# A change to a kernel

A Trainium2 kernel in Tile for eight cores. Each change is traced through the code before it is run; then its result is given, and at the end why.

## The inputs

From the reference program:

~~~python
kernel_name = 'mk_adj_resnorm_d4_adj_r2_037baf'
~~~

The reference program's inputs, by name, type and shape, before any split over the cores:

~~~text
x: bfloat16 [4096, 128]
adj: bfloat16 [4096, 4096]
L0_gnn_d_list: bfloat16 [3, 4096]
L0_gnn_weight: bfloat16 [128, 128]
L0_gnn_filt: bfloat16 [3, 4096]
L0_gnn_bias: bfloat16 [128]
L1_gnn_t: bfloat16 [1]
L1_gnn_alpha: bfloat16 [1]
L1_gnn_W: bfloat16 [128, 128]
L1_gnn_b: bfloat16 [128]
L2_gnn_W1: bfloat16 [128, 128]
L2_gnn_b1: bfloat16 [128]
L2_gnn_W2: bfloat16 [128, 128]
L2_gnn_b2: bfloat16 [128]
L3_gnn_W: bfloat16 [128, 256]
L3_gnn_b: bfloat16 [128]
~~~

## The kernel

This version passes the check below.

~~~python
import concourse.bass as bass
from concourse import mybir
BF = mybir.dt.bfloat16
F32 = mybir.dt.float32
U32 = mybir.dt.uint32
U16 = mybir.dt.uint16
ALU = mybir.AluOpType
AF = mybir.ActivationFunctionType
AX = mybir.AxisListType
C8 = ("core_a", "core_b", "hbm")
G8 = [list(range(8))]
NB = 4
R = 8
def input_shard_spec():
    return {
        "adj": (C8, None),
        "L0_gnn_d_list": (None, C8),
        "L0_gnn_filt": (None, C8),
    }
def kernel(tc, ins, outs):
    nc = tc.nc
    out = outs[0]
    V, S, T, P = nc.vector, nc.scalar, nc.tensor, nc.gpsimd
    with (
        tc.sbuf_pool(name="const", bufs=1) as cp,
        tc.sbuf_pool(name="work", bufs=4) as wp,
        tc.psum_pool(name="ps", bufs=4) as pp,
        tc.psum_pool(name="acc", bufs=2) as ap,
        tc.manual_schedule(),
    ):
        S.preload_act_table_set("natural_log_exp_and_others")
        def ps(shape, dt=F32):
            return pp.tile(shape, dt, name="ps", tag="ps")
        def accA(shape, dt=F32):
            return ap.tile(shape, dt, name="accA", tag="accA")
        def accB(shape, dt=F32):
            return ap.tile(shape, dt, name="accB", tag="accB")
        def acc4():
            return [accA([128, 128]), accA([128, 128]), accB([128, 128]), accB([128, 128])]
        def const(name, shape, dt=BF):
            return cp.tile(shape, dt, name=name)
        A = const("A", [128, R, NB, 512])
        adj = ins["adj"][:, :].rearrange("(p b) c -> p b c", b=NB)
        X0 = const("X0", [128, R, NB, 128])
        xsrc = ins["x"][:, :].rearrange("(r p b) f -> p r b f", r=R, b=NB)
        def load_a(r):
            nc.sync.dma_start(out=A[:, r], in_=adj[:, :, r * 512:(r + 1) * 512])
        def load_x(c):
            nc.sync.dma_start(out=X0[:, 2 * c:2 * c + 2], in_=xsrc[:, 2 * c:2 * c + 2])
        def load(name, shape, src):
            t = const(name, shape)
            nc.sync.dma_start(out=t[:], in_=src)
            return t
        for c in range(3):
            load_a(2 * c)
            load_x(c)
            load_a(2 * c + 1)
        load_a(6)
        load_x(3)
        W0 = load("W0", [128, 128], ins["L0_gnn_weight"][:, :])
        dl = load("dl", [128, 3, NB], ins["L0_gnn_d_list"][:, :].rearrange("k (p b) -> p k b", b=NB))
        fl = load("fl", [128, 3, NB], ins["L0_gnn_filt"][:, :].rearrange("k (p b) -> p k b", b=NB))
        alc = load("alc", [128, 1], ins["L1_gnn_alpha"][:].partition_broadcast(128))
        load_a(7)
        W1 = load("W1", [128, 128], ins["L1_gnn_W"][:, :])
        W3 = load("W3", [128, 256], ins["L3_gnn_W"][:, :])
        B0 = load("B0", [128, 128], ins["L0_gnn_bias"][:].partition_broadcast(128))
        W2a = load("W2a", [128, 128], ins["L2_gnn_W1"][:, :])
        W2b = load("W2b", [128, 128], ins["L2_gnn_W2"][:, :])
        b1r = load("b1r", [1, 128], ins["L2_gnn_b1"][:].rearrange("(o p) -> o p", o=1))
        B1 = load("B1", [128, 128], ins["L1_gnn_b"][:].partition_broadcast(128))
        B2 = load("B2", [128, 128], ins["L2_gnn_b2"][:].partition_broadcast(128))
        B3 = load("B3", [128, 128], ins["L3_gnn_b"][:].partition_broadcast(128))
        pid = nc.sync.partition_id()
        xloc = load("xloc", [128, NB, 128], ins["x"][bass.ds(pid * 512, 512), :].rearrange("(p b) f -> p b f", b=NB))
        warm = const("warm", [128, 512])
        V.memset(warm[:], 0.0)
        identf = const("identf", [128, 128], F32)
        P.memset(identf[:], 0.0)
        P.affine_select(out=identf[:], in_=identf[:], compare_op=ALU.not_equal, fill=1.0, base=0,
                        pattern=[[-1, 128]], channel_multiplier=1)
        ident = const("ident", [128, 128])
        V.tensor_copy(ident[:], identf[:])
        ones_f = const("ones_f", [128, 1], F32)
        V.memset(ones_f[:], 1.0)
        onesr = const("onesr", [1, 128])
        V.memset(onesr[:], 1.0)
        avg = const("avg", [128, 128])
        V.memset(avg[:], 2.0 ** -7)
        eps = const("eps", [128, 1], F32)
        V.memset(eps[:], 1e-5)
        for _ in range(8):
            wps = ps([128, 512])
            T.matmul(wps[:], warm[:, 0:128], warm[:], start=True, stop=True)
        XV, X1, X2, X3, ZG = ([const(f"{n}{b}", [128, R, 128]) for b in range(NB)] for n in ("XV", "X1", "X2", "X3", "ZG"))
        XR = [const(f"XR{b}", [128, R, 129]) for b in range(NB)]
        RA = const("RA", [128, 2, R, 128])
        XF = [const(f"XF{h}", [128, R, 2, 128]) for h in range(2)]
        stat = [const(f"stat{b}", [128, 128]) for b in range(NB)]
        P.memset(RA[:], -0.5)
        hp = const("hp", [128, NB, 4, 32])
        P.memset(hp[:], 0.0)
        P.memset(hp[:, :, :, 4:7], -0.5)
        masks = const("masks", [128, 3, 4], U32)
        for i, m in enumerate((0xFFF, 0x3F8, 0xC07)):
            P.memset(masks[:, i], m)
        iop = const("iop", [128, 1], F32)
        P.iota(iop[:], pattern=[[0, 1]], base=0, channel_multiplier=8, allow_small_or_imprecise_dtypes=True)
        ioh = const("ioh", [128, 4, 8], F32)
        P.iota(ioh[:], pattern=[[1024, 4], [1, 8]], base=0, channel_multiplier=0, allow_small_or_imprecise_dtypes=True)
        every = XV + X1 + X2 + X3 + ZG + XR + XF + [RA]
        AT = const("AT", [128, 32, 512])
        with tc.collective(replica_groups=G8, shared_outs=[t[:] for t in every], sems=7 * NB + 2 * NB) as cc:
            pool_sems = list(cc.sems)
            def send(dst, src, pat="R p f -> S p R f"):
                s = pool_sems.pop()
                cc.remote_dma_broadcast_einops(dst, src, remote_sem=s, repeat=pat)
                cc.wait_inc(s, 16, acquire=[dst])
            def wave(phases, step, extra=()):
                todo = []
                for p in phases:
                    for b in range(NB):
                        todo.append((p[1] + b * (p[2] if len(p) > 2 else step), len(todo), p[0], (b,)))
                for f, t in extra:
                    todo.append((t, len(todo), f, ()))
                for _, _, f, a in sorted(todo, key=lambda x: x[:2]):
                    f(*a)
            def keep_warm(n):
                wps = ps([128, 512])
                for _ in range(n):
                    T.matmul(wps[:], warm[:, 0:128], warm[:], start=True, stop=True)
            rsp = const("rsp", [128, NB, 4], F32)
            acc0 = accA([128, 512])
            def mm0(r):
                for jb in range(NB):
                    T.matmul(acc0[:], X0[:, r, jb], AT[:, r * 4 + jb, :],
                             start=(r == 0 and jb == 0), stop=(r == 7 and jb == 3))
            sc3 = const("sc3", [128, 3, NB], F32)
            scl = const("scl", [128, NB], F32)
            al = const("al", [128, 1], F32)
            oma = const("oma", [128, 1], F32)
            for r in range(R):
                for hb in range(2):
                    tp = ps([128, 2, 4, 128], BF)
                    for q in range(2):
                        for b in range(NB):
                            T.transpose(tp[:, q, b], A[:, r, b, bass.ds(2 * hb + q, 128, step=4)], ident[:])
                    dst = AT[:, r * 4 + 2 * hb:r * 4 + 2 * hb + 2, :]
                    src = tp[:].rearrange("p q b c -> p q (b c)")
                    V.tensor_copy(dst, src)
                if r > 0:
                    mm0(r - 1)
                if r % 2:
                    c = r // 2
                    for b in (1, 2, 3):
                        junk = wp.tile([128, 2, 512], BF, name="junk")
                        S.activation(junk[:], A[:, 2 * c:2 * c + 2, b], AF.Copy, accum_out=rsp[:, b, c:c + 1])
                    junk = wp.tile([128, 2, 512], BF, name="junk")
                    V.tensor_scalar(junk[:], A[:, 2 * c:2 * c + 2, 0], 1.0, 0.0, op0=ALU.mult, op1=ALU.add,
                                    accum_out=rsp[:, 0, c:c + 1])
            mm0(7)
            V.tensor_mul(sc3[:], dl[:], dl[:])
            V.tensor_mul(sc3[:], sc3[:], fl[:])
            V.tensor_add(scl[:], sc3[:, 0], sc3[:, 1])
            V.tensor_add(scl[:], scl[:], sc3[:, 2])
            v = const("v", [128, NB, 128])
            uT0 = const("uT0", [128, NB, 128])
            v_ps = {}
            def w0(b):
                S.copy(uT0[:, b], acc0[:, b * 128:(b + 1) * 128])
                v_ps[b] = ps([128, 128])
                T.matmul(v_ps[b][:], uT0[:, b], W0[:], start=True, stop=True)
            def w0v(b):
                V.tensor_scalar_mul(v[:, b], v_ps[b][:], scl[:, b:b + 1])
                send(XV[b][:], v[:, b])
            wave([(w0, 0), (w0v, 0.3)], 0.2)
            keep_warm(5)
            rs = const("rs", [128, NB], F32)
            V.reduce_sum(rs[:], rsp[:], axis=AX.X)
            V.tensor_copy(al[:], alc[:])
            V.tensor_scalar(oma[:], al[:], -1.0, 1.0, op0=ALU.mult, op1=ALU.add)
            lnr = const("lnr", [128, NB], F32)
            S.activation(lnr[:], rs[:], AF.Ln)
            dcol = const("dcol", [128, 3, NB], F32)
            dd = dcol[:, 0]
            S.activation(dd, lnr[:], AF.Exp, scale=-0.5)
            hln = const("hln", [128, NB], F32)
            nhln = const("nhln", [128, NB], F32)
            V.tensor_scalar_mul(hln[:], lnr[:], 0.5)
            V.tensor_scalar_mul(nhln[:], lnr[:], -0.5)
            deg = const("deg", [128, NB], F32)
            V.tensor_scalar(deg[:], rs[:], al[:, 0:1], oma[:, 0:1], op0=ALU.mult, op1=ALU.add)
            dz = const("dz", [128, NB], F32)
            V.tensor_single_scalar(dz[:], deg[:], 0.0, op=ALU.is_equal)
            ndz = const("ndz", [128, NB], F32)
            V.tensor_scalar(ndz[:], dz[:], -1.0, 1.0, op0=ALU.mult, op1=ALU.add)
            V.tensor_add(deg[:], deg[:], dz[:])
            ideg = const("ideg", [128, NB], F32)
            V.reciprocal(ideg[:], deg[:])
            V.tensor_mul(ideg[:], ideg[:], ndz[:])
            V.tensor_scalar_mul(dcol[:, 1], ideg[:], al[:, 0:1])
            V.tensor_scalar_mul(dcol[:, 2], ideg[:], oma[:, 0:1])
            WT1 = const("WT1", [128, 128])
            W3T = const("W3T", [128, 2, 128])
            dB = const("dB", [128, 3, 512], F32)
            def prep_w():
                pt = ps([128, 128], BF)
                T.transpose(pt[:], W1[:], ident[:])
                S.copy(WT1[:], pt[:])
                pt = ps([128, 2, 128], BF)
                for h in range(2):
                    T.transpose(pt[:, h], W3[:, h * 128:(h + 1) * 128], ident[:])
                S.copy(W3T[:], pt[:])
            def prep_rows(i):
                pdb = ps([128, 512])
                for b in range(NB):
                    T.matmul(pdb[:, b * 128:(b + 1) * 128], dcol[:, i, b:b + 1].broadcast_to([128, 128]), identf[:],
                             start=True, stop=True)
                S.copy(dB[:, i], pdb[:])
            E = []
            for k in range(2):
                for h in range(2):
                    e = A[:, 4 * k + 2 * h:4 * k + 2 * h + 2].rearrange("p r b c -> p (r b c)").bitcast(F32)
                    P.iota(e.bitcast(U32), pattern=[[1024, 2], [1, 8], [8, 128]], base=h * 2048, channel_multiplier=0)
                    E.append(e)
            class Norm:
                def stats(self, t):
                    self.t = t
                    self.st = wp.tile([128, 6], F32, name="st")
                    V.bn_stats(self.st[:], t)
                def rstd(self, bias=None):
                    self.mv = wp.tile([128, 2], F32, name="mv")
                    V.bn_aggr(self.mv[:], self.st[:])
                    rl = wp.tile([128, 1], F32, name="rl")
                    S.activation(rl[:], self.mv[:, 1:2], AF.Ln, bias=eps[:, 0:1])
                    if bias is not None:
                        self.rx = wp.tile([128, 1], F32, name="rx")
                        S.activation(self.rx[:], rl[:], AF.Exp, scale=-0.5, bias=bias)
                    self.rr = wp.tile([128, 1], F32, name="rr")
                    S.activation(self.rr[:], rl[:], AF.Exp, scale=-0.5)
                def apply(self, out_, scale=None, eng=V):
                    scale = self.rr if scale is None else scale
                    eng.tensor_scalar(out_, self.t, self.mv[:, 0:1], scale[:, 0:1], op0=ALU.subtract, op1=ALU.mult)
            def mm_t(acc_, Xc, jb):
                for r in range(R):
                    for b in range(NB):
                        T.matmul(acc_[b][:], Xc[jb][:, r], AT[:, r * 4 + jb, b * 128:(b + 1) * 128],
                                 start=(jb == 0 and r == 0), stop=False)
            def mm_t_last(acc_, Xc, b):
                for r in range(R):
                    T.matmul(acc_[b][:], Xc[3][:, r], AT[:, r * 4 + 3, b * 128:(b + 1) * 128],
                             start=False, stop=(r == R - 1))
            x1 = const("x1", [128, NB, 128])
            x1s = const("x1s", [128, NB, 128])
            nrm = {}
            prep_w()
            acc1 = acc4()
            for b in range(NB):
                T.matmul(acc1[b][:], ident[:], xloc[:, b], start=True, stop=False)
                T.matmul(acc1[b][:], avg[:], B0[:], start=False, stop=False)
            for jb in range(NB - 1):
                for r in range(R):
                    for b in range(NB):
                        T.matmul(acc1[b][:], AT[:, r * 4 + jb, b * 128:(b + 1) * 128], XV[jb][:, r],
                                 start=False, stop=False)
                if jb == 0:
                    prep_rows(2)
                    prep_rows(1)
                    prep_rows(0)
            def s1_mm(b):
                for r in range(R):
                    T.matmul(acc1[b][:], AT[:, r * 4 + 3, b * 128:(b + 1) * 128], XV[3][:, r],
                             start=False, stop=(r == R - 1))
            def s1_stats(b):
                nrm[b] = Norm()
                nrm[b].stats(acc1[b][:])
            def s1_rstd(b):
                nrm[b].rstd()
            def s1_out(b):
                nrm[b].apply(x1[:, b])
                send(X1[b][:], x1[:, b])
            wave([(s1_mm, 0, 0.5), (s1_stats, 0.75), (s1_rstd, 1.1), (s1_out, 1.85)], 0.6)
            keep_warm(5)
            x2 = const("x2", [128, NB, 128])
            xd = const("xd", [128, NB, 128])
            acc2 = acc4()
            mm_t(acc2, X1, 0)
            for b in range(NB):
                pt = ps([128, 128], BF)
                T.transpose(pt[:], x1[:, b], ident[:])
                V.tensor_mul(x1s[:, b], pt[:], dB[:, 2, b * 128:(b + 1) * 128])
            mm_t(acc2, X1, 1)
            mm_t(acc2, X1, 2)
            uTs, pss, ts_ = {}, {}, {}
            def s2_u(b):
                uTs[b] = wp.tile([128, 128], BF, name="uT")
                V.tensor_mul(uTs[b][:], acc2[b][:], dB[:, 1, b * 128:(b + 1) * 128])
                pss[b] = ps([128, 128])
                T.matmul(pss[b][:], avg[:], B1[:], start=True, stop=False)
                T.matmul(pss[b][:], x1s[:, b], WT1[:], start=False, stop=False)
            def s2_w(b):
                T.matmul(pss[b][:], uTs[b][:], WT1[:], start=False, stop=True)
            def s2_t(b):
                ts_[b] = wp.tile([128, 128], F32, name="t")
                V.scalar_tensor_tensor(ts_[b][:], pss[b][:], 0.0, x1[:, b], op0=ALU.max, op1=ALU.add)
            def t_stats(b):
                nrm[b] = Norm()
                nrm[b].stats(ts_[b][:])
            def s2_rstd(b):
                nrm[b].rstd(bias=nhln[:, b:b + 1])
            def s2_out(b):
                nrm[b].apply(xd[:, b], nrm[b].rx)
                send(X2[b][:], xd[:, b])
            wave([(lambda b: mm_t_last(acc2, X1, b), 0, 0.5), (s2_u, 0.7), (s2_w, 1.0), (s2_t, 1.4), (t_stats, 1.75), (s2_rstd, 2.1),
                  (s2_out, 2.85)], 0.93)
            keep_warm(5)
            for b in range(NB):
                nrm[b].apply(x2[:, b], eng=P)
            xd_d = nc.dram_tensor("xd_d", [4096, 128], BF)
            xd_v = xd_d[:, :].rearrange("(b p r) f -> b p r f", b=NB, r=R)
            for b in range(NB):
                nc.sync.dma_start(out=xd_v[b], in_=X2[b][:])
            acc3 = acc4()
            for jb in range(NB - 1):
                mm_t(acc3, X2, jb)
            zT = const("zT", [128, NB, 128])
            x2b = const("x2b", [128, NB, 128], F32)
            for b in range(NB):
                P.tensor_add(x2b[:, b], x2[:, b], B2[:])
            def s3_u(b):
                uTs[b] = wp.tile([128, 128], BF, name="uT")
                V.tensor_mul(uTs[b][:], acc3[b][:], dB[:, 0, b * 128:(b + 1) * 128])
            zbs = {}
            def s3_w(b):
                pss[b] = ps([128, 256])
                T.matmul(pss[b][:, 0:128], b1r[:], onesr[:], start=True, stop=False)
                T.matmul(pss[b][:, 0:128], W2a[:], uTs[b][:], start=False, stop=True)
            def s3_zb(b):
                zbs[b] = wp.tile([128, 128], F32, name="zb")
                S.copy(zbs[b][:], pss[b][:, 0:128])
            def s3_z(b):
                V.scalar_tensor_tensor(zT[:, b], pss[b][:, 0:128], 0.1, zbs[b][:], op0=ALU.mult, op1=ALU.max)
                send(ZG[b][:], zT[:, b])
            def s3_sq(b):
                zbs[b] = wp.tile([128, 128], F32, name="zsq")
                S.activation(zbs[b][:], zT[:, b], AF.Square)
            def s3_psq(b):
                T.matmul(pss[b][:, 128:129], zbs[b][:], ones_f[:], start=True, stop=True)
            r1s = {}
            def s3_h1(b):
                q = pss[b][:, 128:129].broadcast_to([128, 4])
                V.tensor_copy(hp[:, b, :, 0], q)
                V.tensor_scalar(hp[:, b, :, 3], q, 2.0 ** -22, 1e-10, op0=ALU.mult, op1=ALU.add)
            def s3_h2(b):
                r1s[b] = wp.tile([128, 4], F32, name="r1")
                V.tensor_sub(r1s[b][:], pss[b][:, 128:129].broadcast_to([128, 4]), hp[:, b, :, 0])
            def s3_h3(b):
                V.tensor_copy(hp[:, b, :, 1], r1s[b][:])
            def s3_h4(b):
                V.tensor_sub(hp[:, b, :, 2], r1s[b][:], hp[:, b, :, 1])
            def s3_tr(b):
                T.transpose(pss[b][:, 192:256].bitcast(BF), hp[:, b].rearrange("p g j -> p (g j)"), ident[:])
            def s3_ra(b):
                S.copy(stat[b][:], pss[b][:, 192:256].bitcast(BF))
                for rh in range(2):
                    g = 2 * (b % 2) + rh
                    send(RA[32 * g + 4:32 * g + 7, b // 2], stat[b][0:3])
            order = [(0, 0), (1, 0), (0, 1), (1, 1), (2, 0), (2, 1), (3, 0), (3, 1)]
            gs = {}
            def dist_z(s):
                b, h = order[s]
                gs[s] = g = [accB([128, 512]) if (2 * s + c // 2) % 3 == 2 else ps([128, 512]) for c in range(4)]
                if s > 1:
                    T.matmul(g[0][:], warm[:, 0:128], warm[:], start=True, stop=True)
                for c in range(4):
                    jb, rh = 2 * h + c // 2, c % 2
                    T.matmul(g[c][:], zT[:, b], ZG[jb][:, 4 * rh:4 * rh + 4].rearrange("p r f -> p (r f)"),
                             start=True, stop=False)
            def dist_n(s):
                b, h = order[s]
                e = E[(b % 2) * 2 + h]
                eh = e.bitcast(BF).rearrange("p (c two) -> p c two", two=2)
                g = gs[s]
                for c in range(4):
                    k, rh = 32 * c, c % 2
                    T.matmul(g[c][:], stat[b][k:k + 32],
                             RA[k:k + 32, h, 4 * rh:4 * rh + 4].rearrange("p r f -> p (r f)"),
                             start=False, stop=True, tile_position=(k, 0))
                for c in range(4):
                    S.copy(eh[:, c * 512:(c + 1) * 512, 1], g[c][:])
            def dist(s):
                dist_z(s)
                dist_n(s)
            def warm_a():
                wps = accA([128, 512])
                T.matmul(wps[:], warm[:, 0:128], warm[:], start=True, stop=True)
            wave([(lambda b: mm_t_last(acc3, X2, b), 0, 0.5), (s3_u, 0.7), (s3_w, 1.0), (s3_zb, 1.3), (s3_z, 1.55), (s3_sq, 1.85),
                  (s3_psq, 2.1), (s3_h1, 2.4), (s3_h2, 2.65), (s3_h3, 2.85), (s3_h4, 3.05), (s3_tr, 3.25), (s3_ra, 3.5)], 0.6,
                 extra=[(warm_a, 2.75), (warm_a, 3.1), (warm_a, 3.4), (warm_a, 3.75), (warm_a, 4.0), (warm_a, 4.5)])
            bits = const("bits", [128, NB, 3, 4], U32)
            Sk = const("Sk", [128, NB, 4], F32)
            d2 = const("d2", [128, NB], F32)
            xl = const("xl", [128, NB, 129])
            lob = const("lob", [128, NB, 4])
            hif = const("hif", [128, NB, 4], F32)
            oht = const("oht", [128, NB, 4, 128])
            cand = const("cand", [128, NB, 24], F32)
            top = const("top", [128, NB, 8], F32)
            gat = {}
            lps, ws = {}, {}
            rr24 = const("rr24", [128, 3, 8])
            acc5 = [accA([128, 2, 128]) for _ in range(2)]
            def biggest(s):
                b, h = order[s]
                e = E[(b % 2) * 2 + h]
                for half in range(2 if s in (0, 7) else 1):
                    w = 1024 if s in (0, 7) else 2048
                    n = ncand[b]
                    V.max(cand[:, b, n:n + 8], e[:, half * w:(half + 1) * w])
                    ncand[b] += 8
            ncand = [0] * NB
            def merge(b):
                last = b == NB - 1
                V.max(top[:, b], cand[:, b, 0:ncand[b]])
                ws[b] = wp.tile([128, 4], F32, name="w")
                V.tensor_scalar(ws[b][:], top[:, b, 0:4], -2.0, 1e-10, op0=ALU.mult, op1=ALU.max)
                V.tensor_tensor(bits[:, b], top[:, b, 0:4].bitcast(U32).unsqueeze(1).broadcast_to([128, 3, 4]), masks[:],
                                op=ALU.bitwise_and)
                if last:
                    V.tensor_copy(lob[:, b], bits[:, b, 1])
                else:
                    S.copy(lob[:, b], bits[:, b, 1])
                S.copy(hif[:, b], bits[:, b, 2])
            def chain(b):
                last = b == NB - 1
                w = ws[b]
                S.activation(w[:], w[:], AF.Ln)
                S.activation(w[:], w[:], AF.Exp, scale=0.5)
                ss = wp.tile([128, 1], F32, name="ss")
                S.activation(Sk[:, b], w[:], AF.Exp, scale=-0.5, accum_out=ss[:])
                S.activation(ss[:], ss[:], AF.Ln, bias=rs[:, b:b + 1])
                S.activation(d2[:, b:b + 1], ss[:], AF.Exp, scale=-0.5)
                S.activation(xl[:, b, 128:129], ss[:], AF.Exp, scale=-0.5, bias=hln[:, b:b + 1])
                if last:
                    V.tensor_scalar_mul(xl[:, b, 0:128], x2[:, b], d2[:, b:b + 1])
                else:
                    S.activation(xl[:, b, 0:128], x2[:, b], AF.Copy, scale=d2[:, b:b + 1])
                for k in range(4):
                    if k == (1 if b > 1 else 3):
                        send(XR[b][:], xl[:, b])
                    gat[b, k] = const(f"gt{b}{k}", [128, 128])
                    P.indirect_dma_start(gat[b, k][:], None, xd_d[:, :],
                                         bass.IndirectOffsetOnAxis(ap=bits[:, b, 0, k:k + 1], axis=0))
            def spread(b):
                lps[b] = ps([128, 512])
                for k in range(4):
                    T.matmul(lps[b][:, k * 128:(k + 1) * 128], lob[:, b, k:k + 1].broadcast_to([128, 128]), ident[:],
                             start=True, stop=True)
                if b < NB - 1:
                    lbs = wp.tile([128, 512], BF, name="lbs")
                    S.copy(lbs[:], lps[b][:])
                    lps[b] = lbs
            def onehot(b):
                V.tensor_scalar(oht[:, b].rearrange("p k i -> p (k i)"), lps[b][:], iop[:, 0:1], None, op0=ALU.is_equal)
            def mm5(jb):
                for r in range(R):
                    for h in range(2):
                        T.matmul(acc5[h][:].rearrange("p q i -> p (q i)"), XR[jb][:, r, 0:128],
                                 AT[:, r * 4 + jb, h * 256:(h + 1) * 256], start=(jb == 0 and r == 0), stop=False)
            for s in range(3):
                dist(s)
            biggest(0)
            dist(3)
            biggest(1)
            dist(4)
            biggest(2)
            merge(0)
            chain(0)
            dist(5)
            biggest(3)
            dist(6)
            merge(1)
            spread(0)
            chain(1)
            biggest(4)
            dist(7)
            spread(1)
            mm5(0)
            biggest(5)
            merge(2)
            chain(2)
            mm5(1)
            biggest(6)
            spread(2)
            mm5(2)
            S.copy(rr24[:, 0], XR[0][:, :, 128])
            S.copy(rr24[:, 1], XR[1][:, :, 128])
            S.copy(rr24[:, 2], XR[2][:, :, 128])
            biggest(7)
            merge(3)
            for b in range(3):
                onehot(b)
            spread(3)
            keep_warm(2)
            onehot(3)
            chain(3)
            M = const("M", [128, 16, 32], F32)
            V.tensor_tensor(M[:], ioh[:].rearrange("p b r -> p (b r)").unsqueeze(1).broadcast_to([128, 16, 32]),
                            hif[:].rearrange("p b k -> p (b k)").unsqueeze(2).broadcast_to([128, 16, 32]), op=ALU.is_equal)
            ohp = accB([128, 16, 24])
            prod = const("prod", [128, 16, 24], F32)
            wlate = const("wlate", [128, 16, 9], F32)
            wgt = const("wgt", [128, 16], F32)
            for n in range(16):
                T.matmul(ohp[:, n], oht[:, n // 4, n % 4], rr24[:].rearrange("p b r -> p (b r)"), start=True, stop=True)
            keep_warm(4)
            V.tensor_mul(prod[:], ohp[:], M[:, :, 0:24])
            V.reduce_sum(wlate[:, :, 8], prod[:], axis=AX.X)
            ohl = accB([128, 16, 8])
            for n in range(16):
                T.matmul(ohl[:, n], oht[:, n // 4, n % 4], XR[3][:, :, 128], start=True, stop=True)
            V.tensor_mul(wlate[:, :, 0:8], ohl[:], M[:, :, 24:32])
            V.reduce_sum(wgt[:], wlate[:], axis=AX.X)
            V.tensor_mul(wgt[:], wgt[:], Sk[:].rearrange("p b k -> p (b k)"))
            x3 = const("x3", [128, NB, 128])
            x3T = const("x3T", [128, NB, 128])
            for h in range(2):
                for r in range(R):
                    T.matmul(acc5[h][:].rearrange("p q i -> p (q i)"), XR[3][:, r, 0:128],
                             AT[:, r * 4 + 3, h * 256:(h + 1) * 256], start=False, stop=False)
            def s5_near(b):
                h, q = b // 2, b % 2
                for k in range(4):
                    dg = wp.tile([128, 128], BF, name="dg", tag=f"dg{k}")
                    if k == 3:
                        S.activation(dg[:], ident[:], AF.Copy, scale=wgt[:, 4 * b + k:4 * b + k + 1])
                    else:
                        V.tensor_scalar_mul(dg[:], ident[:], wgt[:, 4 * b + k:4 * b + k + 1])
                    T.matmul(acc5[h][:, q], gat[b, k][:], dg[:], start=False, stop=(q == 1 and k == 3))
            def s5_u(b):
                uTs[b] = wp.tile([128, 128], BF, name="uT")
                S.copy(uTs[b][:], acc5[b // 2][:, b % 2])
            def s5_w(b):
                pss[b] = ps([128, 128])
                T.matmul(pss[b][:], uTs[b][:], W2b[:], start=True, stop=True)
            def s5_t(b):
                ts_[b] = wp.tile([128, 128], F32, name="t")
                V.scalar_tensor_tensor(ts_[b][:], pss[b][:], d2[:, b:b + 1], x2b[:, b], op0=ALU.mult, op1=ALU.add)
            def s5_out(b):
                nrm[b].apply(x3[:, b])
                send(X3[b][:], x3[:, b])
            for b in range(NB):
                s5_near(b)
            wave([(s5_u, 0, 0.2), (s5_w, 0.3, 0.2), (s5_t, 0.7), (t_stats, 1.1), (s1_rstd, 1.45), (s5_out, 2.2)], 0.8)
            keep_warm(5)
            x4 = const("x4", [128, NB, 128])
            outv = out[:, :].rearrange("(r p h q) f -> h p r q f", r=R, h=2, q=2)
            acc6 = acc4()
            mm_t(acc6, X3, 0)
            for b in range(NB):
                pt = ps([128, 128], BF)
                T.transpose(pt[:], x3[:, b], ident[:])
                S.copy(x3T[:, b], pt[:])
            mm_t(acc6, X3, 1)
            mm_t(acc6, X3, 2)
            def s6_u(b):
                uTs[b] = wp.tile([128, 128], BF, name="uT")
                S.copy(uTs[b][:], acc6[b][:])
                pss[b] = ps([128, 128])
                T.matmul(pss[b][:], avg[:], B3[:], start=True, stop=False)
                T.matmul(pss[b][:], x3T[:, b], W3T[:, 0], start=False, stop=False)
            def s6_w(b):
                T.matmul(pss[b][:], uTs[b][:], W3T[:, 1], start=False, stop=True)
            def s6_t(b):
                ts_[b] = wp.tile([128, 128], F32, name="t")
                V.scalar_tensor_tensor(ts_[b][:], pss[b][:], 0.0, x3[:, b], op0=ALU.max, op1=ALU.add)
            def s6_out(b):
                h, q = b // 2, b % 2
                nrm[b].apply(x4[:, b])
                send(XF[h][:, :, q], x4[:, b])
                if b == 1:
                    nc.sync.dma_start(out=outv[0], in_=XF[0][:])
                elif b == 3:
                    nc.sync.dma_start(out=outv[1], in_=XF[1][:])
            wave([(lambda b: mm_t_last(acc6, X3, b), 0, 0.5), (s6_u, 0.7), (s6_w, 1.0), (s6_t, 1.4), (t_stats, 1.75), (s1_rstd, 2.1),
                  (s6_out, 2.85)], 0.75)
~~~

## The check

Each version is built for the chip and then run in the instruction-level simulator with its race detector on. The run must end, and the outputs must be finite and agree with the reference within bounds. A version can fail by a data race, a semaphore race, a deadlock, NaN or inf, wrong values, a read of memory that it has not written, or a refusal by the build. The simulator fills memory that was never written with NaN and refuses most reads of bytes that still belong to an earlier tile. Tile gives a tile its slot at its first write; tiles of one tag take their slots in the order in which the code first writes them, while other ready work may be reordered; a deadlock over slots is found when the kernel is built. The race detector takes semaphore waits and drains, with what follows from them, as order. Queue order serves between TensorE's matmuls and transposes, except in the row-tile case below; on another engine it does not order a compute instruction's write after an earlier compute instruction's read, whatever the distance. It also counts as data races, when nothing orders them, two engines on one PSUM bank and 32-partition quadrant, reads included; two matmuls from different row tiles of one tiling mode into one bank and quadrant; and two Pool instructions in which different Q7 cores both read or both write the same 16 partitions, the cores being counted from each operand's start partition. A wait on an engine's compute instruction covers its earlier compute instructions. Most reads of SBUF or PSUM bytes last written under another tensor's name are refused, padding included.

## Change 1, to the kernel above

~~~diff
--- before.py
+++ after.py
@@ -67,7 +67,7 @@
         B0 = load("B0", [128, 128], ins["L0_gnn_bias"][:].partition_broadcast(128))
         W2a = load("W2a", [128, 128], ins["L2_gnn_W1"][:, :])
         W2b = load("W2b", [128, 128], ins["L2_gnn_W2"][:, :])
-        b1r = load("b1r", [1, 128], ins["L2_gnn_b1"][:].rearrange("(o p) -> o p", o=1))
+        b1r = load("b1r", [128, 128], ins["L2_gnn_b1"][:].partition_broadcast(128))
         B1 = load("B1", [128, 128], ins["L1_gnn_b"][:].partition_broadcast(128))
         B2 = load("B2", [128, 128], ins["L2_gnn_b2"][:].partition_broadcast(128))
         B3 = load("B3", [128, 128], ins["L3_gnn_b"][:].partition_broadcast(128))
@@ -83,8 +83,6 @@
         V.tensor_copy(ident[:], identf[:])
         ones_f = const("ones_f", [128, 1], F32)
         V.memset(ones_f[:], 1.0)
-        onesr = const("onesr", [1, 128])
-        V.memset(onesr[:], 1.0)
         avg = const("avg", [128, 128])
         V.memset(avg[:], 2.0 ** -7)
         eps = const("eps", [128, 1], F32)
@@ -184,9 +182,9 @@
             dcol = const("dcol", [128, 3, NB], F32)
             dd = dcol[:, 0]
             S.activation(dd, lnr[:], AF.Exp, scale=-0.5)
-            hln = const("hln", [128, NB], F32)
+            sqr = const("sqr", [128, NB], F32)
+            S.activation(sqr[:], lnr[:], AF.Exp, scale=0.5)
             nhln = const("nhln", [128, NB], F32)
-            V.tensor_scalar_mul(hln[:], lnr[:], 0.5)
             V.tensor_scalar_mul(nhln[:], lnr[:], -0.5)
             deg = const("deg", [128, NB], F32)
             V.tensor_scalar(deg[:], rs[:], al[:, 0:1], oma[:, 0:1], op0=ALU.mult, op1=ALU.add)
@@ -279,7 +277,7 @@
             def s1_out(b):
                 nrm[b].apply(x1[:, b])
                 send(X1[b][:], x1[:, b])
-            wave([(s1_mm, 0, 0.5), (s1_stats, 0.75), (s1_rstd, 1.1), (s1_out, 1.85)], 0.6)
+            wave([(s1_mm, 0, 0.5), (s1_stats, 0.75), (s1_rstd, 1.4), (s1_out, 2.05)], 0.6)
             keep_warm(5)
             x2 = const("x2", [128, NB, 128])
             xd = const("xd", [128, NB, 128])
@@ -311,8 +309,8 @@
             def s2_out(b):
                 nrm[b].apply(xd[:, b], nrm[b].rx)
                 send(X2[b][:], xd[:, b])
-            wave([(lambda b: mm_t_last(acc2, X1, b), 0, 0.5), (s2_u, 0.7), (s2_w, 1.0), (s2_t, 1.4), (t_stats, 1.75), (s2_rstd, 2.1),
-                  (s2_out, 2.85)], 0.93)
+            wave([(lambda b: mm_t_last(acc2, X1, b), 0, 0.5), (s2_u, 0.7, 0.6), (s2_w, 1.0, 0.6), (s2_t, 1.4), (t_stats, 2.1), (s2_rstd, 2.96),
+                  (s2_out, 4.1)], 0.93)
             keep_warm(5)
             for b in range(NB):
                 nrm[b].apply(x2[:, b], eng=P)
@@ -330,10 +328,10 @@
             def s3_u(b):
                 uTs[b] = wp.tile([128, 128], BF, name="uT")
                 V.tensor_mul(uTs[b][:], acc3[b][:], dB[:, 0, b * 128:(b + 1) * 128])
+                pss[b] = ps([128, 256])
+                T.matmul(pss[b][:, 0:128], b1r[:], avg[:], start=True, stop=False)
             zbs = {}
             def s3_w(b):
-                pss[b] = ps([128, 256])
-                T.matmul(pss[b][:, 0:128], b1r[:], onesr[:], start=True, stop=False)
                 T.matmul(pss[b][:, 0:128], W2a[:], uTs[b][:], start=False, stop=True)
             def s3_zb(b):
                 zbs[b] = wp.tile([128, 128], F32, name="zb")
@@ -369,8 +367,8 @@
             gs = {}
             def dist_z(s):
                 b, h = order[s]
-                gs[s] = g = [accB([128, 512]) if (2 * s + c // 2) % 3 == 2 else ps([128, 512]) for c in range(4)]
-                if s > 1:
+                gs[s] = g = [accB([128, 512]) if (2 * s + c // 2) % 3 == 0 else ps([128, 512]) for c in range(4)]
+                for _ in range(0 if s < 2 else 2):
                     T.matmul(g[0][:], warm[:, 0:128], warm[:], start=True, stop=True)
                 for c in range(4):
                     jb, rh = 2 * h + c // 2, c % 2
@@ -394,9 +392,10 @@
             def warm_a():
                 wps = accA([128, 512])
                 T.matmul(wps[:], warm[:, 0:128], warm[:], start=True, stop=True)
-            wave([(lambda b: mm_t_last(acc3, X2, b), 0, 0.5), (s3_u, 0.7), (s3_w, 1.0), (s3_zb, 1.3), (s3_z, 1.55), (s3_sq, 1.85),
-                  (s3_psq, 2.1), (s3_h1, 2.4), (s3_h2, 2.65), (s3_h3, 2.85), (s3_h4, 3.05), (s3_tr, 3.25), (s3_ra, 3.5)], 0.6,
-                 extra=[(warm_a, 2.75), (warm_a, 3.1), (warm_a, 3.4), (warm_a, 3.75), (warm_a, 4.0), (warm_a, 4.5)])
+            wave([(lambda b: mm_t_last(acc3, X2, b), 0, 0.5), (s3_u, 0.7, 0.5), (s3_w, 1.0, 0.5), (s3_zb, 1.35, 0.5),
+                  (s3_z, 1.65, 0.5), (s3_sq, 2.05), (s3_psq, 2.75), (s3_h1, 3.05), (s3_h2, 3.25), (s3_h3, 3.45), (s3_h4, 3.65),
+                  (s3_tr, 3.9), (s3_ra, 4.2)], 0.55,
+                 extra=[(warm_a, 2.6), (warm_a, 2.9), (warm_a, 3.5), (warm_a, 4.0), (lambda: dist_z(0), 4.8)])
             bits = const("bits", [128, NB, 3, 4], U32)
             Sk = const("Sk", [128, NB, 4], F32)
             d2 = const("d2", [128, NB], F32)
@@ -419,38 +418,38 @@
                     V.max(cand[:, b, n:n + 8], e[:, half * w:(half + 1) * w])
                     ncand[b] += 8
             ncand = [0] * NB
-            def merge(b):
-                last = b == NB - 1
-                V.max(top[:, b], cand[:, b, 0:ncand[b]])
-                ws[b] = wp.tile([128, 4], F32, name="w")
-                V.tensor_scalar(ws[b][:], top[:, b, 0:4], -2.0, 1e-10, op0=ALU.mult, op1=ALU.max)
-                V.tensor_tensor(bits[:, b], top[:, b, 0:4].bitcast(U32).unsqueeze(1).broadcast_to([128, 3, 4]), masks[:],
-                                op=ALU.bitwise_and)
-                if last:
-                    V.tensor_copy(lob[:, b], bits[:, b, 1])
-                else:
-                    S.copy(lob[:, b], bits[:, b, 1])
-                S.copy(hif[:, b], bits[:, b, 2])
-            def chain(b):
-                last = b == NB - 1
-                w = ws[b]
-                S.activation(w[:], w[:], AF.Ln)
-                S.activation(w[:], w[:], AF.Exp, scale=0.5)
-                ss = wp.tile([128, 1], F32, name="ss")
-                S.activation(Sk[:, b], w[:], AF.Exp, scale=-0.5, accum_out=ss[:])
-                S.activation(ss[:], ss[:], AF.Ln, bias=rs[:, b:b + 1])
-                S.activation(d2[:, b:b + 1], ss[:], AF.Exp, scale=-0.5)
-                S.activation(xl[:, b, 128:129], ss[:], AF.Exp, scale=-0.5, bias=hln[:, b:b + 1])
-                if last:
+            def merge(b0, n):
+                for b in range(b0, b0 + n):
+                    V.max(top[:, b], cand[:, b, 0:ncand[b]])
+                bl = slice(b0, b0 + n)
+                V.tensor_scalar(w4[:, bl], top[:, bl, 0:4], -2.0, 1e-10, op0=ALU.mult, op1=ALU.max)
+                V.tensor_tensor(bits[:, bl], top[:, bl, 0:4].bitcast(U32).unsqueeze(2).broadcast_to([128, n, 3, 4]),
+                                masks[:].unsqueeze(1).broadcast_to([128, n, 3, 4]), op=ALU.bitwise_and)
+                if b0 == 3:
+                    V.tensor_copy(lob[:, bl], bits[:, bl, 1])
+            def chain(b0, n):
+                bl = slice(b0, b0 + n)
+                S.activation(w4[:, bl], w4[:, bl], AF.Ln)
+                S.activation(w4[:, bl], w4[:, bl], AF.Exp, scale=0.5)
+                for b in range(b0, b0 + n):
+                    S.activation(Sk[:, b], w4[:, b], AF.Exp, scale=-0.5, accum_out=ss[:, b:b + 1])
+                for b in range(b0, b0 + n):
+                    S.activation(ss[:, b:b + 1], ss[:, b:b + 1], AF.Ln, bias=rs[:, b:b + 1])
+                S.activation(d2[:, bl], ss[:, bl], AF.Exp, scale=-0.5)
+                if b0 < 3:
+                    S.copy(lob[:, bl], bits[:, bl, 1])
+                S.copy(hif[:, bl], bits[:, bl, 2])
+            def scaled(b0, n):
+                for b in range(b0, b0 + n):
                     V.tensor_scalar_mul(xl[:, b, 0:128], x2[:, b], d2[:, b:b + 1])
-                else:
-                    S.activation(xl[:, b, 0:128], x2[:, b], AF.Copy, scale=d2[:, b:b + 1])
-                for k in range(4):
-                    if k == (1 if b > 1 else 3):
-                        send(XR[b][:], xl[:, b])
+                    V.tensor_mul(xl[:, b, 128:129], d2[:, b:b + 1], sqr[:, b:b + 1])
+            def fetch(b, ks):
+                for k in ks:
                     gat[b, k] = const(f"gt{b}{k}", [128, 128])
                     P.indirect_dma_start(gat[b, k][:], None, xd_d[:, :],
                                          bass.IndirectOffsetOnAxis(ap=bits[:, b, 0, k:k + 1], axis=0))
+            w4 = const("w4", [128, NB, 4], F32)
+            ss = const("ss", [128, NB], F32)
             def spread(b):
                 lps[b] = ps([128, 512])
                 for k in range(4):
@@ -462,48 +461,60 @@
                     lps[b] = lbs
             def onehot(b):
                 V.tensor_scalar(oht[:, b].rearrange("p k i -> p (k i)"), lps[b][:], iop[:, 0:1], None, op0=ALU.is_equal)
-            def mm5(jb):
-                for r in range(R):
+            def mm5(jb, rs_=range(R)):
+                for r in rs_:
                     for h in range(2):
                         T.matmul(acc5[h][:].rearrange("p q i -> p (q i)"), XR[jb][:, r, 0:128],
                                  AT[:, r * 4 + jb, h * 256:(h + 1) * 256], start=(jb == 0 and r == 0), stop=False)
-            for s in range(3):
-                dist(s)
+            dist_n(0)
+            dist(1)
+            dist(2)
             biggest(0)
             dist(3)
             biggest(1)
             dist(4)
             biggest(2)
-            merge(0)
-            chain(0)
             dist(5)
             biggest(3)
+            merge(0, 2)
+            chain(0, 2)
+            fetch(0, (0, 1))
             dist(6)
-            merge(1)
-            spread(0)
-            chain(1)
             biggest(4)
+            scaled(0, 2)
+            send(XR[0][:], xl[:, 0])
+            send(XR[1][:], xl[:, 1])
+            fetch(0, (2, 3))
+            fetch(1, (0, 1, 2, 3))
             dist(7)
-            spread(1)
+            biggest(5)
+            merge(2, 1)
+            chain(2, 1)
+            fetch(2, (0,))
             mm5(0)
-            biggest(5)
-            merge(2)
-            chain(2)
+            biggest(6)
+            scaled(2, 1)
+            send(XR[2][:], xl[:, 2])
+            fetch(2, (1, 2, 3))
             mm5(1)
-            biggest(6)
-            spread(2)
-            mm5(2)
+            for b in range(3):
+                spread(b)
             S.copy(rr24[:, 0], XR[0][:, :, 128])
             S.copy(rr24[:, 1], XR[1][:, :, 128])
-            S.copy(rr24[:, 2], XR[2][:, :, 128])
             biggest(7)
-            merge(3)
+            merge(3, 1)
+            mm5(2, range(4))
+            spread(3)
+            mm5(2, range(4, 8))
             for b in range(3):
                 onehot(b)
-            spread(3)
-            keep_warm(2)
+            V.tensor_copy(rr24[:, 2], XR[2][:, :, 128])
             onehot(3)
-            chain(3)
+            chain(3, 1)
+            scaled(3, 1)
+            fetch(3, (0,))
+            send(XR[3][:], xl[:, 3])
+            fetch(3, (1, 2, 3))
             M = const("M", [128, 16, 32], F32)
             V.tensor_tensor(M[:], ioh[:].rearrange("p b r -> p (b r)").unsqueeze(1).broadcast_to([128, 16, 32]),
                             hif[:].rearrange("p b k -> p (b k)").unsqueeze(2).broadcast_to([128, 16, 32]), op=ALU.is_equal)
@@ -551,7 +562,7 @@
                 send(X3[b][:], x3[:, b])
             for b in range(NB):
                 s5_near(b)
-            wave([(s5_u, 0, 0.2), (s5_w, 0.3, 0.2), (s5_t, 0.7), (t_stats, 1.1), (s1_rstd, 1.45), (s5_out, 2.2)], 0.8)
+            wave([(s5_u, 0, 0.2), (s5_w, 0.3, 0.2), (s5_t, 0.7), (t_stats, 1.3), (s1_rstd, 2.0), (s5_out, 3.0)], 0.8)
             keep_warm(5)
             x4 = const("x4", [128, NB, 128])
             outv = out[:, :].rearrange("(r p h q) f -> h p r q f", r=R, h=2, q=2)
@@ -582,5 +593,5 @@
                     nc.sync.dma_start(out=outv[0], in_=XF[0][:])
                 elif b == 3:
                     nc.sync.dma_start(out=outv[1], in_=XF[1][:])
-            wave([(lambda b: mm_t_last(acc6, X3, b), 0, 0.5), (s6_u, 0.7), (s6_w, 1.0), (s6_t, 1.4), (t_stats, 1.75), (s1_rstd, 2.1),
-                  (s6_out, 2.85)], 0.75)
+            wave([(lambda b: mm_t_last(acc6, X3, b), 0, 0.5), (s6_u, 0.7), (s6_w, 1.0), (s6_t, 1.4), (t_stats, 1.95), (s1_rstd, 2.6),
+                  (s6_out, 3.55)], 0.75)
~~~

### Trace

1. Hunks in order.
- `b1r` becomes [128,128], broadcast over partitions; `onesr` is removed.
- `hln` is replaced by `sqr = exp(0.5*lnr)`.
- The phase times of the s1 and s2 waves move.
- `pss[b]` and the bias matmul move from `s3_w` into `s3_u`, with `avg` as rhs.
- In `dist_z` the `accB` choice goes from remainder 2 to remainder 0, and two warm matmuls run for s≥2.
- The s3 wave is retimed, has four `warm_a`, and `dist_z(0)` runs inside it.
- `merge`/`chain` take ranges; `scaled` and `fetch` are new; `w4` and `ss` become const tiles.
- The schedule after the wave is rewritten, `mm5` gains `rs_`, and `keep_warm(2)` goes.
- The s5 and s6 waves are retimed.

2. Is the new bias the same number? `T.matmul(pss[b][:, 0:128], b1r[:], avg[:], start=True, stop=False)` gives out[m,n] = Σ over 128 k of b1[m]·2^-7 = b1[m]. Before, K was 1 with ones. Both operands are bf16 in SBUF on 128 partitions, and the free size stays at 256 bytes. `onesr` has no reader left in the printed code. The value is unchanged.

3. s1 wave: stats 0.75+0.6b, rstd 1.4+0.6b, out 2.05+0.6b. Per b the order holds. Tags `st`, `mv`, `rl`, `rr` have four slots for four blocks, so no slot is needed twice inside the wave. `acc1[b]` is read up to `s1_out(3)` at 3.85, and `acc2` is first written after the wave. Nothing sits ahead of its producer.

4. s2 wave: `mm_t_last` 0, .5, 1, 1.5; `s2_u` .7, 1.3, 1.9, 2.5; `s2_w` 1.0 to 2.8; `s2_t` 1.4, 2.33, 3.26, 4.19; stats 2.1 to 4.89; rstd 2.96 to 5.75; out 4.1 to 6.89. All four `pss` can be live together, and `ps` has bufs=4. The preceding `pt` tiles are last read by `V.tensor_mul(x1s...)`, written before the wave. `uT` and `t` have four slots as well. `nrm[b].apply(x2[:, b], eng=P)` follows the wave and needs `mv` and `rr` of all four: still held. The next `t` and `mv` writes are in s5, behind those reads.

5. s3 wave slots. `s3_u(b)` at .7, 1.2, 1.7, 2.2 first writes `pss[b]`; the four take all four `ps` slots. `pss[b]` is last read in `s3_ra(b)`: 4.2, 4.75, 5.3, 5.85. `dist_z(0)` at 4.8 makes c=0,1 with 0%3==0, so `accB`, and c=2,3 with 1%3, so `ps`. Is there a `ps` slot? `pss[0]` and `pss[1]` have their last reads at 4.2 and 4.75, both issued before 4.8: two slots for two tiles. `accB` held `acc3[2]` and `acc3[3]`, last read by `s3_u` at 1.7 and 2.2. All four tiles get slots without anything later in program order.

6. Could `dist_z(0)` stall TensorE into a cycle? After it TensorE still has `s3_tr(2)` at 5.0 and `s3_tr(3)` at 5.55. It waits for ZG[0] and ZG[1] from all cores, sent in `s3_z` at 1.65 and 2.15, whose producers precede 4.8 everywhere. Later `s3_ra` sends do not feed ZG. The wait ends.

7. Other s3 phases: zb 1.35+.5b, z 1.65+.5b, sq 2.05+.55b, psq 2.75, h1 3.05, h2 3.25, h3 3.45, h4 3.65, tr 3.9, ra 4.2. `zbs[b]` is rebound in sq after z has used it. `psq` with start=True clears the bits of its bank, but the group at 0:128 stopped in `s3_w`. `warm_a` at 2.6 onward takes `accA`, and `acc3[0]`, `acc3[1]` were last read at .7 and 1.2.

8. dist tiles, by 2s and 2s+1: s=1 ps,accB; s=2 ps,ps; s=3 accB,ps; s=4 ps,accB; s=5 ps,ps; s=6 accB,ps; s=7 ps,accB. At most four `ps` and two `accB`, each s fully drained by `S.copy` in `dist_n(s)` before the next s in program order. The two warm matmuls on `g[0]` are followed by start=True over all 512 columns: overwritten, and ordered on the TensorE queue. The four row-tile matmuls have four separate banks.

9. E reuse: E indexes for s=0..7 are 0,2,1,3,0,1,2,3. `dist(4)` follows `biggest(0)`, `dist(5)` follows `biggest(2)`, `dist(6)` follows `biggest(1)`, `dist(7)` follows `biggest(3)`. Each scan precedes the overwrite, and Tile tracks the WAR edge.

10. Candidate counts: b0 from s=0 (16) and s=2 (8) = 24; b1 s=1,3 = 16; b2 s=4,5 = 16; b3 s=6 (8) and s=7 (16) = 24. `merge(0, 2)` comes after `biggest(3)`, `merge(2, 1)` after `biggest(5)`, `merge(3, 1)` after `biggest(7)`. All candidates read are written.

11. Is the wider `bitwise_and` legal? For n=2 the top operand is steps [8,2],[0,3],[1,4]: three free dims plus partition. The Trainium skill's page on DVE scalar operands gives `s3s3d3_tt` three 3-D patterns, and the SBUF page keeps partitions in a separate channel count. The operand fits on that reading. bits[b,i,k] = top[b,k] & masks[i,k], as before.

12. `w4` and `ss`: `w4[:, bl]` is written by V in `merge`, read and rewritten by S in `chain`. `ss[:, b:b+1]` is first written by `accum_out`, as a fresh pool tile was before. `w4` and `ss` are bound before the first call `merge(0, 2)`. `d2 = exp(-0.5 ss)`; `xl[...,128] = d2*sqr` = exp(-0.5 ss)·sqrt(rs), equal to the old exp with bias `hln`.

13. lob and hif: for b<3 lob comes from `chain`, and `spread(0..2)` comes after `chain(2, 1)`. For b=3 V writes lob in `merge(3, 1)`, before `spread(3)`. hif[3] is from `chain(3, 1)`, ahead of M. lob values are multiples of 8 up to 1016, exact in bf16.

14. fetch coverage: b0 (0,1)+(2,3); b1 all; b2 (0)+(1,2,3); b3 (0)+(1,2,3). Sixteen `gat` entries, each once. XR sends: four, each after its `scaled`. Semaphores popped: XV, X1, X2, ZG, XR, X3 4 each = 24, RA 8, XF 4, total 36 = 9*NB. No semaphore is shared.

15. Waits late on: TensorE `mm5(2, range(4))` waits XR[2] before `spread(3)`; `onehot(3)` on V waits `spread(3)`; `V.tensor_copy(rr24[:, 2], ...)` also waits XR[2]. XR[2] needs `scaled(2, 1)`, before them on V, which needs `chain(2, 1)` on S, behind the dist(7) copies. No dependence returns to the waiting instructions. `rr24[:,2]` is written before the `ohp` matmuls. `mm5(2)` covers r 0..3 and 4..7, and start stays only on jb=0, r=0.

16. ps at the end: `spread(0..2)` release through `lbs` copies, three of four `lbs` slots; `spread(3)` holds one until `onehot(3)`. `ohp` and `ohl` take `accB` after gs[7].

17. s5: t .7, stats 1.3, rstd 2.0, out 3.0, step .8. s6: t 1.4, stats 1.95, rstd 2.6, out 3.55, step .75. Order per b holds and four slots suffice. SBUF shrinks overall: the `w` and `ss` pool tags and `onesr` leave.

18. Weighing: no fault found. The riskiest new access is `dist_z(0)` inside the wave taking two `ps` slots; `(s3_ra, 4.2)` with step 0.55 puts `s3_ra(1)` at 4.75, ahead of 4.8, which closes it. Residual doubt lies in the three-dim `bitwise_and`. The forecast is a pass.

Verdict before the run: it passes the check (chance of passing: 88 in 100).

### Result

The version passed the check.

## Why change 1 passed

A near version deadlocked:

~~~text
concourse.bass_interp.DeadlockException: Deadlock detected!
Tile ps_1215 (needed by I-1219, InstMatmult from kernel.py::375) is waiting for a slot of tag 'ps' (without tag= or offset=, a tile's tag is its name) of pool 'ps' (bufs=4); all of that tag's slots are held by ps_1144, ps_1156, ps_1213, ps_1214.
If the tiles on a line above must be live at the same time, raise bufs= for their tag or give some of them another tag.
Core 0, ins I-1220, InstMatmult from kernel.py::375 deadlocked waiting for instruction I-1219, InstMatmult from kernel.py::375 to start in instruction I-1220
[cut]
~~~

From that version to this one:

~~~diff
--- before.py
+++ after.py
@@ -368,5 +368,5 @@
             def dist_z(s):
                 b, h = order[s]
-                gs[s] = g = [accB([128, 512]) if (2 * s + c // 2) % 3 == 2 else ps([128, 512]) for c in range(4)]
+                gs[s] = g = [accB([128, 512]) if (2 * s + c // 2) % 3 == 0 else ps([128, 512]) for c in range(4)]
                 for _ in range(0 if s < 2 else 2):
                     T.matmul(g[0][:], warm[:, 0:128], warm[:], start=True, stop=True)
@@ -396,5 +396,5 @@
                   (s3_z, 1.65, 0.5), (s3_sq, 2.05), (s3_psq, 2.75), (s3_h1, 3.05), (s3_h2, 3.25), (s3_h3, 3.45), (s3_h4, 3.65),
                   (s3_tr, 3.9), (s3_ra, 4.2)], 0.55,
-                 extra=[(warm_a, 2.6), (warm_a, 2.9), (warm_a, 3.5), (warm_a, 4.0), (lambda: dist_z(0), 4.7)])
+                 extra=[(warm_a, 2.6), (warm_a, 2.9), (warm_a, 3.5), (warm_a, 4.0), (lambda: dist_z(0), 4.8)])
             bits = const("bits", [128, NB, 3, 4], U32)
             Sk = const("Sk", [128, NB, 4], F32)
~~~

The place most easily broken is `dist_z(0)` inside the s3 wave, where all four `pss[b]` occupy tag `ps` (bufs=4). `pss[b]` is last read in `s3_ra(b)`, at 4.2, 4.75, 5.3 and 5.85. The last TensorE write to it is `s3_tr(b)`, at 3.9, 4.45, 5.0 and 5.55.

With `% 3 == 0`, s=0 puts c=0,1 in `accB` and c=2,3 in `ps`. It therefore needs two `ps` slots, those of `pss[0]` and `pss[1]`, whose transposes TensorE has already been given.

With `% 3 == 2`, as in the near version, all four tiles are `ps`. Its message shows ps_1215 refused while ps_1144, ps_1156, ps_1213 and ps_1214 hold the slots. Likely ps_1213 and ps_1214 are `g[0]` and `g[1]`, ps_1215 is `g[2]`, and the older pair is `pss[2]` and `pss[3]`.

Freeing `pss[2]` needs `s3_tr(2)`, a TensorE transpose written after the blocked matmul. `tc.manual_schedule()` keeps TensorE's instructions in the order in which the code writes them, so the cycle closes. The message shows I-1220 waiting behind I-1219.

At 4.7 the near version still got two slots, though `s3_ra(1)` stands at 4.75: its `S.copy` is on ScalarE and is not blocked. So by the code the remainder decides; neither edit was run alone.

On a chip. No chip run of this version is shown, and a pass in the simulator leaves that open.

The trace in hindsight. The forecast was right. Step 5 decided it: "c=0,1 with 0%3==0, so `accB`" and "two slots for two tiles".

Step 18 is not false, since with two tiles that order is enough, but it names a ground that is not needed: `s3_ra(1)` at 4.75, "ahead of 4.8, which closes it". The near message likely shows two new tiles placed with `dist_z(0)` at 4.7, before 4.75. The line that closes the risk is `% 3 == 0`. At 4.8 with four `ps` tiles, `pss[2]` and `pss[3]` would still be held, their transposes coming at 5.0 and 5.55 (not run).

The other counts hold: the `dist` tile kinds, E order 0,2,1,3,0,1,2,3, candidates 24, 16, 16, 24, and 36 semaphores. The pass settles for this check the doubt about the three-dimensional `bitwise_and`.

To carry over. When a block that takes several tiles of one tag is moved into a wave whose earlier tiles still hold that tag's slots, count the slots it needs against the tiles whose remaining work neither sits behind it on the same engine's queue nor waits for work that does. Under `tc.manual_schedule()`, when a TensorE matmul waits for the slot, a later reader on another engine can still free it; a later TensorE transpose cannot.
